# A change to a kernel

A Trainium2 kernel in raw Bass. Each change is traced through the code before it is run; then its result is given, and at the end why.

## The inputs

From the reference program:

~~~python
kernel_name = 'mk_decoder_preln_d2_seqx_r4_8694d9'
~~~

The reference program's inputs, by name, type and shape:

~~~text
x: float32 [8, 256, 256]
ctx_2048: float32 [8, 256, 512]
mask_BxS2_fk1: float32 [8, 256]
mask_BxS2_if0: int32 [8, 256]
L0_attn_Wq: float32 [256, 256]
L0_attn_Wk: float32 [256, 256]
L0_attn_Wv: float32 [256, 256]
L0_attn_Wo: float32 [256, 256]
L0_attn_bo: float32 [256]
L0_xattn_W_src: float32 [512, 512]
L0_xattn_b_src: float32 [512]
L0_xattn_W_tgt: float32 [256, 256]
L0_xattn_b_tgt: float32 [256]
L0_xattn_W_out: float32 [256, 512]
L0_xattn_b_out: float32 [256]
L0_ffn_w_router: float32 [256, 8]
L0_ffn_b_router: float32 [8]
L0_ffn_w1: float32 [8, 256, 1024]
L0_ffn_b1: float32 [8, 1024]
L0_ffn_w2: float32 [8, 1024, 256]
L0_ffn_b2: float32 [8, 256]
L1_attn_Wq: float32 [256, 256]
L1_attn_Wk: float32 [256, 256]
L1_attn_Wv: float32 [256, 256]
L1_attn_Wo: float32 [256, 256]
L1_xattn_W_in: float32 [256, 256]
L1_xattn_b_in: float32 [256]
L1_xattn_g_res: float32 [256]
L1_xattn_g_init: float32 [512]
L1_ffn_gate_w: float32 [8, 256]
L1_ffn_gate_b: float32 [8]
L1_ffn_expert_w: float32 [8, 256, 256]
L1_ffn_expert_b: float32 [8, 256]
~~~

## The kernel

This version passes the check below. Parts that the changes do not touch are left out, as marked.

~~~python
from contextlib import ExitStack
import concourse.bass as bass
from concourse import mybir
F32 = mybir.dt.float32
BF16 = mybir.dt.bfloat16
I32 = mybir.dt.int32
U32 = mybir.dt.uint32
ALU = mybir.AluOpType
ACT = mybir.ActivationFunctionType
X = mybir.AxisListType.X
P = 128
NB = 8
S = 256
TB = S // P
D = 256
# ... lines 16 to 21 left out
F = 1024
FT = F // P
XH, XD = 8, 32
RH, RD = 16, 16
# ... lines 26 to 33 left out
        self.sem, self.per = sem, per
# ... lines 35 to 37 left out
class HalfSignal:
    def __init__(self, sems, per, first=0):
        self.sems, self.per, self.first = sems, per, first
    def __call__(self, b, j=None):
        i, h = b
        return self.sems[h], i * self.per + (self.first + (self.per if j is None else j))
class OwnSignal:
    def __init__(self, sem, per):
        self.sem, self.per = sem, per
# ... lines 47 to 50 left out
        self.sems, self.per = sems, per
# ... lines 52 to 55 left out
        for sem, count in [(s.sem, 2 * s.per)] if isinstance(s, OwnSignal) else [(x, s.per) for x in s.sems]:
# ... lines 57 to 61 left out
def decoder(nc, a):
    with ExitStack() as ctx:
        def sb(name, shape, dt=F32):
            return ctx.enter_context(nc.sbuf_tensor(name, shape, dt))
        def sem(name):
            return ctx.enter_context(nc.semaphore(name))
        g = {}
        bank = [[ctx.enter_context(nc.psum_tensor(f"bank{h}{k}", [P, 512], F32)) for k in range(4)]
                for h in range(2)]
# ... lines 71 to 77 left out
        for name, shape in (("qkv_w", [P, DT, 768]), ("attn_out_w", [P, DT, D]), ("win_w", [P, DT, D]),
                            ("gate_w", [P, DT, NE]), ("rope_cos", [P, TB, 512]), ("rope_sin", [P, TB, 512]),
                            ("b_in", [P, D]), ("gate_b", [P, NE]), ("g_res", [P, DT]),
# ... lines 81 to 83 left out
        for name, per, first in (("sent", 64, 32), ("p_in", 32, 0), ("got_in", 64, 0)):
            g[name] = HalfSignal([sem(f"{name}{h}") for h in range(2)], per, first)
# ... lines 86 to 101 left out
def norm_stats(dve, x, stats, mv, var, got, b, scale_add=(1.0, LN_EPS)):
    h = b[1]
    for t in range(TB):
        dve.bn_stats(stats[h][:, t, :], x(t)).then_inc(got["stats"].sem, 1)
    for t in range(TB):
        dve.wait_ge(*got["stats"](b, t + 1))
        dve.bn_aggr(mv[h][:, t, :], stats[h][:, t, :]).then_inc(got["mv"].sem, 1)
    dve.wait_ge(*got["mv"](b))
    dve.tensor_scalar(var[h][:, :], mv[h][:, :, 1], *scale_add, ALU.mult, ALU.add).then_inc(got["var"].sem, 1)
def norm_apply(dve, x, xn, mv, rstd, got, b):
    h = b[1]
    dve.wait_ge(*got["rstd"](b))
    for t in range(TB):
        dve.tensor_scalar(xn[h][:, t, :], x(t), mv[h][:, t, 0:1], rstd[h][:, t:t + 1],
                          ALU.subtract, ALU.mult).then_inc(got["xn"].sem, 1)
# ... lines 117 to 121 left out
def layer0(nc, a, g, used):
    with ExitStack() as ctx:
# ... lines 124 to 127 left out
        def sem(name):
            used.append(ctx.enter_context(nc.semaphore(name)))
            return used[-1]
        def sig(name, per):
            return Signal(sem(name), per)
        def turns(name, per):
            return HalfSignal([sem(f"{name}{h}") for h in range(2)], per)
# ... lines 135 to 146 left out
        bank, x_all = g["bank"], g["x_all"]
# ... lines 148 to 161 left out
        before = sb("before", [P, P])
# ... lines 163 to 165 left out
        mhalf = sb("mhalf", [P, TB])
# ... lines 167 to 203 left out
        s_const, s_x, s_cast = sem("layer0_constants_loaded"), sem("x_loaded"), sem("constants_cast")
        s_zero, s_set = sem("zeros_set"), sem("memsets_done")
        src_in = HalfSignal([sem(f"src_loaded{h}") for h in range(2)], 48)
# ... lines 207 to 232 left out
        def load(eng, out, src_ap, s, bc=False):
            eng.dma_start(out, src_ap.partition_broadcast(P) if bc else src_ap).then_inc(s, 16)
# ... lines 235 to 245 left out
        layer1_loads = [
# ... lines 247 to 251 left out
            (g["b_in"][:, :], a["L1_xattn_b_in"].partition_broadcast(P)), (g["gate_b"][:, :], a["L1_ffn_gate_b"].partition_broadcast(P)),
# ... lines 253 to 260 left out
        def _(sp):
            def load_src(n, h):
                sp.dma_start(src[h][:, :, :], a["ctxT"][bass.ds(n * DC, DC), :].rearrange("(c p) s -> p c s", p=P)).then_inc(src_in.sems[h], 16)
                sp.dma_start(mask_row[h][:, :], a["mask"][bass.ds(n * S, S)].partition_broadcast(P)).then_inc(src_in.sems[h], 16)
                sp.dma_start(mask_col[h][:, :], a["maskC"][:, bass.ds(n * TB, TB)]).then_inc(src_in.sems[h], 16)
            sp.dma_start(x_all[:, 0:4, :], x_tiles[:, 0:4, :]).then_inc(s_x, 16)
            for out, src_ap in const_loads[:8]:
                sp.dma_start(out, src_ap).then_inc(s_const, 16)
            for h in range(2):
                load_src(h, h)
            with sp.Fori(0, PAIRS - 1) as i:
                for h in range(2):
                    sp.wait_ge(*xq_r((i, h)))
                    sp.wait_ge(*xv_r((i, h)))
                    sp.wait_ge(*mb_r((i, h)))
                    load_src(i * 2 + (h + 2), h)
        @block.gpsimd
        def _(pool):
            pool.memset(zeros[:, :], 0.0).then_inc(s_zero, 1)
            pool.memset(mhalf[:, :], -0.5).then_inc(s_set, 1)
            pool.memset(onesb[:, :], 1.0).then_inc(s_set, 1)
            pool.memset(carry[:, :], 0.0).then_inc(s_set, 1)
            pool.iota(expert_ids[:, :, :], [[0, 4], [1, NE]], base=0, channel_multiplier=0,
                      allow_small_or_imprecise_dtypes=True).then_inc(s_set, 1)
            pool.wait_ge(s_zero, 1)
# ... lines 286 to 288 left out
            pool.wait_ge(s_set, 4)
            pool.wait_ge(s_const, n_const)
            pool.wait_ge(s_x, 64)
            def power(N, b):
                pool.wait_ge(*N["var"](b))
                pool.tensor_tensor(rstd[b[1]][:, :], var[b[1]][:, :], mhalf[:, :], ALU.pow).then_inc(N["rstd"].sem, 1)
            with pool.Fori(0, PAIRS) as i:
                B = [(i, 0), (i, 1)]
                for b in B:
                    power(N1, b)
                for b in B:
                    x = x_all[:, bass.ds(tile_of(b), TB), :]
                    pool.wait_ge(*N1["xn"](b))
                    pool.tensor_tensor(idle[:, 2 * 0 + b[1]:2 * 0 + b[1] + 1], mhalf[:, 0:1], mhalf[:, 0:1], ALU.add).then_inc(idle_r.sem, 1)
                    pool.tensor_tensor(x, x, lin_b[:, :].unsqueeze(1).broadcast_to([P, TB, D]), ALU.add).then_inc(xb1.sem, 1)
                for b in B:
                    power(N2, b)
                for b in B:
# ... lines 307 to 309 left out
                    for t in range(TB):
                        pool.tensor_tensor(xv[h][:, t, :], vb[h][:, t, :], mask_col[h][:, t:t + 1].broadcast_to([P, D]),
                                           ALU.mult).then_inc(xv_r.sem, 1)
                for b in B:
                    x = x_all[:, bass.ds(tile_of(b), TB), :]
                    pool.wait_ge(*N2["xn"](b))
                    pool.tensor_tensor(idle[:, 2 * 1 + b[1]:2 * 1 + b[1] + 1], mhalf[:, 0:1], mhalf[:, 0:1], ALU.add).then_inc(idle_r.sem, 1)
                    pool.tensor_tensor(x, x, out_b[:, :].unsqueeze(1).broadcast_to([P, TB, D]), ALU.add).then_inc(xb2.sem, 1)
                for b in B:
                    power(N3, b)
                for b in B:
                    h = b[1]
                    pool.wait_ge(*slot_r(b))
                    pool.wait_ge(sent.sems[0], sent.first)
                    pool.wait_ge(sent.sems[1], sent.first)
                    pool.tensor_tensor(idle[:, 2 * 2 + b[1]:2 * 2 + b[1] + 1], mhalf[:, 0:1], mhalf[:, 0:1], ALU.add).then_inc(idle_r.sem, 1)
# ... lines 326 to 335 left out
        def _(act):
            for q in range(1, 4):
                act.dma_start(x_all[:, 4 * q:4 * q + 4, :], x_tiles[:, 4 * q:4 * q + 4, :]).then_inc(s_x, 16)
            for out, src_ap in const_loads[8:]:
                act.dma_start(out, src_ap).then_inc(s_const, 16)
            act.wait_ge(s_const, n_const)
            act.activation(identb[:, :], identf[:, :], ACT.Copy).then_inc(s_cast, 1)
            act.activation(beforeb[:, :], before[:, :], ACT.Copy).then_inc(s_cast, 1)
            for out, src_ap in layer1_loads:
                act.dma_start(out, src_ap).then_inc(g["s_l1"], 16)
            def evac(out, psum, waits, done):
                for w in waits:
                    act.wait_ge(*w)
                act.activation(out, psum, ACT.Copy).then_inc(done, 1)
# ... lines 350 to 396 left out
        def _(pe):
            pe.wait_ge(s_const, n_const)
            pe.wait_ge(s_cast, 2)
            pe.wait_ge(s_set, 4)
            with pe.Fori(0, PAIRS) as i:
# ... lines 402 to 506 left out
                def values(b, ch):
# ... lines 508 to 512 left out
                    for j, s in [(j, s) for first in (0, 1) for s in range(TB) for j in (first, first + 2)]:
# ... lines 514 to 561 left out
        def _(dve):
            dve.wait_ge(s_x, 64)
            dve.wait_ge(s_const, n_const)
            dve.wait_ge(s_set, 4)
            with dve.Fori(0, PAIRS) as i:
# ... lines 567 to 602 left out
                for b in B:
# ... lines 604 to 607 left out
                    for t in range(TB):
                        dve.scalar_tensor_tensor(xt(b)(t), bank[h][1][:, t * D:(t + 1) * D], qrec[h][:, t:t + 1], xt(b)(t),
                                                 ALU.mult, ALU.add).then_inc(x1.sem, 1)
# ... lines 611 to 615 left out
                for b in B:
                    h = b[1]
                    dve.wait_ge(*xk_psum(b))
                    for c in range(DT):
                        dve.scalar_tensor_tensor(xk[h][:, c, :], bank[h][0][:, c * S:(c + 1) * S], key_b[:, c:c + 1], mask_row[h][:, :],
                                                 ALU.add, ALU.mult).then_inc(xk_r.sem, 1)
                    dve.wait_ge(*xv_psum(b))
                    dve.tensor_tensor(vb[h][:, :, :], bank[h][3][:, :].rearrange("p (t d) -> p t d", t=TB),
                                      val_b[:, :].unsqueeze(1).broadcast_to([P, TB, D]), ALU.add).then_inc(vb_r.sem, 1)
                for b in B:
                    h = b[1]
                    dve.wait_ge(*xq_psum(b))
                    for c in range(DT):
                        dve.scalar_tensor_tensor(xq[h][:, c, :], bank[h][1][:, c * S:(c + 1) * S], tgt_b[:, c:c + 1], mask_row[h][:, :],
                                                 ALU.add, ALU.mult).then_inc(xq_r.sem, 1)
# ... lines 631 to 657 left out
                for b in B:
# ... lines 659 to 662 left out
                    dve.tensor_tensor(x, bank[h][1][:, :].rearrange("p (t d) -> p t d", t=TB), x, ALU.add).then_inc(x2.sem, TB)
# ... lines 664 to 669 left out
                for b in B:
                    h = b[1]
                    dve.wait_ge(*lg_psum(b))
                    dve.tensor_tensor(logit[h][:, :, :], bank[h][2][:, 0:TB * NE].rearrange("p (t e) -> p t e", t=TB),
                                      router_b[:, :].unsqueeze(1).broadcast_to([P, TB, NE]), ALU.add).then_inc(lg_r.sem, 1)
# ... lines 675 to 689 left out
                    dve.tensor_tensor(ohb[h][:, :, :], oneh[h][:, :, 0, :], oneh[h][:, :, 1, :], ALU.add).then_inc(ohb_r.sem, 1)
                for b in B:
                    h = b[1]
                    dve.wait_ge(*cnt_psum(b))
                    dve.tensor_tensor(taken[h][:, :, :], bank[h][3][:, 0:TB * NE].rearrange("p (t e) -> p t e", t=TB),
                                      carry[:, :].unsqueeze(1).broadcast_to([P, TB, NE]), ALU.add).then_inc(taken_r.sem, 1)
                    dve.wait_ge(*taken_r(b))
                    dve.tensor_tensor(carry[:, :], carry[:, :], bank[h][3][:, 2 * NE:3 * NE], ALU.add).then_inc(carry_r.sem, 1)
                    for t in range(TB):
                        dve.tensor_tensor(posm[h][:, t, :, :], oneh[h][:, t, :, :], taken[h][:, t, :].unsqueeze(1).broadcast_to([P, 2, NE]),
                                          ALU.mult).then_inc(posm_r.sem, 1)
                    dve.wait_ge(*posm_r(b))
                    dve.tensor_reduce(pos[h][:, :, :], posm[h][:, :, :, :], X, ALU.add).then_inc(pos_r.sem, 1)
# ... lines 703 to 708 left out
                    dve.scalar_tensor_tensor(rowf[h][:, :, :], topf[h][:, :, :], float(CAP), posc[h][:, :, :], ALU.mult, ALU.add).then_inc(route_r.sem, 1)
                    dve.wait_ge(*route_r(b, 4))
                    dve.tensor_tensor(slotf[h][:, :, :], rowf[h][:, :, :], over[h][:, :, :], ALU.add).then_inc(route_r.sem, 1)
# ... lines 712 to 718 left out
                    dve.tensor_tensor(wk[h][:, :, :], wk[h][:, :, :], ws[h][:, :].unsqueeze(2).broadcast_to([P, TB, 2]), ALU.mult).then_inc(wgt_r.sem, 1)
                    dve.wait_ge(*wgt_r(b, 3))
                    dve.tensor_reduce(ws[h][:, :], wk[h][:, :, :], X, ALU.add).then_inc(wgt_r.sem, 1)
# ... lines 722 to 726 left out
                    dve.tensor_tensor(g["choice_w"][:, bass.ds(tile_of(b), TB), :], wk[h][:, :, :],
                                      ws[h][:, :].unsqueeze(2).broadcast_to([P, TB, 2]), ALU.mult).then_inc(route_r.sem, 1)
                finish(dve, dve_own)
def experts(nc, a, g, used):
    with ExitStack() as ctx:
# ... lines 732 to 735 left out
        def sem(name):
            used.append(ctx.enter_context(nc.semaphore(name)))
            return used[-1]
        def sig(name, per):
            return Signal(sem(name), per)
        def turns(name, per):
            return HalfSignal([sem(f"{name}{h}") for h in range(2)], per)
        bank, identf = g["bank"], g["identf"]
        w1, w2 = sb2("w1", [P, DT, F]), sb2("w2", [P, FT, D])
        b1, b2 = sb2("b1", [P, FT]), sb2("b2", [P, D])
        rows, rowsT = sb2("rows", [P, len(SLOTS), D]), sb2("rowsT", [P, DT, CAP])
        hid, outr = sb2("hid", [P, FT, CAP]), sb2("outr", [P, len(SLOTS), D])
        decayT, upto = sb("decayT", [P, TB, S]), sb("upto", [P, TB, S])
        uptob, ones = sb("uptob", [P, TB, S], BF16), sb("ones", [P, P])
        place, zero = sb("place", [P, TB]), sb("zero", [P, S])
        g_init, mhalf = sb("g_init", [P, D]), sb("mhalf_m", [P, TB])
        lens = sb2("lens", [P, S], I32)
        patch, square = sb2("patch", [P, TB, DC]), sb2("square", [P, TB, DC])
        lensf, ends, wrap = sb2("lensf", [P, S]), sb2("ends", [P, S]), sb2("wrap", [P, S])
        hit, hits = sb2("hit", [P, TB, S]), sb2("hits", [P, TB])
        edge = sb2("edge", [P, TB, P], BF16)
        plug, pick = sb2("plug", [P, S]), sb2("pick", [P, TB, S])
# ... lines 758 to 764 stand in the diff
        h_psum, h_r = turns("hidden_psum", FT), turns("hidden_r", FT)
        o_psum, o_r = sig("expert_out_psum", 3), sig("expert_out_r", 3)
# ... lines 767 to 784 stand in the diff
                done = out_sent.sems[h]
                sp.dma_start(expert_rows[bass.ds(n * CAP, 2 * P), :].rearrange("(t p) d -> p t d", p=P), outr[h][:, 0:2, :]).then_inc(done, 16)
# ... lines 787 to 798 stand in the diff
            for h in range(2):
                sp.wait_ge(*out_sent((PAIRS - 1, h)))
        @block.gpsimd
        def _(pool):
            pool.memset(mhalf[:, :], -0.5).then_inc(s_set, 1)
            pool.memset(zero[:, :], 0.0).then_inc(s_set, 1)
            pool.memset(ones[:, :], 1.0).then_inc(s_set, 1)
            pool.iota(place[:, :], [[P, TB]], base=0, channel_multiplier=1, allow_small_or_imprecise_dtypes=True).then_inc(s_set, 1)
            def load(n, h):
                pool.dma_start(lens[h][:, :], a["patch_lens"][bass.ds(n * S, S)].partition_broadcast(P)).then_inc(p_in.sems[h], 16)
                pool.dma_start(patch[h][:, :, :], a["ctx"][bass.ds(n * S, S), :].rearrange("(t p) d -> p t d", p=P)).then_inc(p_in.sems[h], 16)
            for h in range(2):
                load(h, h)
            pool.wait_ge(s_set, 4)
            def power(b):
                pool.wait_ge(*ms_r(b))
                pool.tensor_tensor(rrms[b[1]][:, :], msq[b[1]][:, :], mhalf[:, :], ALU.pow).then_inc(rr_r.sem, 1)
            with pool.Fori(0, PAIRS - 1) as i:
                B = [(i, 0), (i, 1)]
                for b in B:
                    power(b)
                for b in B:
# ... lines 821 to 823 left out
                    load(i * 2 + (b[1] + 2), b[1])
            for h in range(2):
                power((PAIRS - 1, h))
        @block.scalar
        def _(act):
            KT = "(c p) n -> p c n"
            act.dma_start(decayT[:, :, :], a["c_decayT"].rearrange(KT, p=P)).then_inc(s_const, 16)
            act.dma_start(upto[:, :, :], a["c_upto"].rearrange(KT, p=P)).then_inc(s_const, 16)
            act.dma_start(g_init[:, :], a["L1_xattn_g_init"][0:D].partition_broadcast(P)).then_inc(s_const, 16)
            act.wait_ge(s_const, n_const)
            act.activation(uptob[:, :, :], upto[:, :, :], ACT.Copy).then_inc(s_cast, 1)
            with act.Fori(0, PAIRS) as i:
# ... lines 836 to 840 left out
                        act.activation(square[h][:, t, :], patch[h][:, t, :], ACT.Square, accum_out=ssum[h][:, t:t + 1]).then_inc(sq_r.sem, 1)
                for j in range(FT):
                    for b in B:
                        h = b[1]
                        act.wait_ge(*h_psum(b, j + 1))
                        act.activation(hid[h][:, j, :], bank[h][j % 4][:, 0:CAP], ACT.Gelu, bias=b1[h][:, j:j + 1]).then_inc(h_r.sems[h], 1)
                for b in B:
                    act.wait_ge(*st_psum(b))
                    act.activation(state[b[1]][:, :, :].rearrange("p t d -> p (t d)"), bank[b[1]][3][:, :], ACT.Copy).then_inc(st_r.sem, 1)
        @block.tensor
        def _(pe):
            pe.wait_ge(s_cast, 1)
            with pe.Fori(0, PAIRS) as i:
# ... lines 854 to 876 stand in the diff
                        for c in range(DT):
                            last = pe.matmul(bank[h][j % 4][:, 0:CAP], w1[h][:, c, j * P:(j + 1) * P], rowsT[h][:, c, :],
                                             start=(c == 0), stop=(c == DT - 1))
                        last.then_inc(h_psum.sems[h], 1)
                for b in B:
                    h = b[1]
                    pe.wait_ge(*u_r(b))
                    pe.wait_ge(*h_r(b))
                    for t in range(TB):
                        for q in range(t + 1):
                            last = pe.matmul(bank[h][3][:, t * D:(t + 1) * D], decayT[:, q, t * P:(t + 1) * P], u[h][:, q, :],
                                             start=(q == 0), stop=(q == t))
                    last.then_inc(st_psum.sem, 1)
# ... lines 890 to 895 stand in the diff
                        last.then_inc(o_psum.sem, 1)
                for b in B:
                    h = b[1]
                    pe.wait_ge(*st_r(b))
                    pe.wait_ge(*pick_r(b))
                    for t in range(TB):
                        for q in range(TB):
                            last = pe.matmul(bank[h][3][:, t * D:(t + 1) * D], pick[h][:, q, t * P:(t + 1) * P], state[h][:, q, :],
# ... lines 904 to 910 stand in the diff
            dve.wait_ge(s_set, 4)
            dve.wait_ge(g["s_l1"], g["n_l1"])
            with dve.Fori(0, PAIRS) as i:
                B = [(i, 0), (i, 1)]
                for b in B:
                    h = b[1]
                    dve.wait_ge(*rt_psum(b))
                    for c in range(DT):
                        dve.tensor_copy(rowsT[h][:, c, :], bank[h][c][:, 0:CAP]).then_inc(rt_r.sem, 1)
                for b in B:
                    h = b[1]
                    dve.wait_ge(*p_in(b))
                    dve.tensor_copy(lensf[h][:, :], lens[h][:, :]).then_inc(ends_r.sem, 1)
                    dve.wait_ge(*ends_r(b, 1))
                    dve.tensor_tensor_scan(ends[h][:, :], lensf[h][:, :], zero[:, :], -1.0, ALU.add, ALU.add).then_inc(ends_r.sem, 1)
# ... lines 926 to 928 left out
                    dve.tensor_tensor(ends[h][:, :], ends[h][:, :], wrap[h][:, :], ALU.add).then_inc(ends_r.sem, 1)
# ... lines 930 to 933 left out
                    dve.tensor_reduce(hits[h][:, :], hit[h][:, :, :], X, ALU.max).then_inc(edge_r.sem, 1)
                    dve.wait_ge(*edge_r(b, 1))
                    for t in range(TB):
                        dve.tensor_scalar(edge[h][:, t, :], ones[:, :], hits[h][:, t:t + 1], None, ALU.mult).then_inc(edge_r.sem, 1)
                for b in B:
                    h = b[1]
                    dve.wait_ge(*sq_r(b))
                    dve.tensor_scalar(msq[h][:, :], ssum[h][:, :], 1.0 / DC, 1e-5, ALU.mult, ALU.add).then_inc(ms_r.sem, 1)
                for b in B:
                    h = b[1]
                    dve.wait_ge(*cs_psum(b))
                    dve.tensor_scalar(plug[h][:, :], bank[h][3][:, 0:S], -1.0, 0.0, ALU.add, ALU.max).then_inc(plug_r.sem, 1)
# ... lines 946 to 949 left out
                    h = b[1]
                    dve.wait_ge(*rr_r(b))
                    for t in range(TB):
                        dve.scalar_tensor_tensor(u[h][:, t, :], patch[h][:, t, 0:D], rrms[h][:, t:t + 1], g_init[:, :],
                                                 ALU.mult, ALU.mult).then_inc(u_r.sem, 1)
                for b in B:
                    h = b[1]
                    dve.wait_ge(*out_sent(b, 0))
                    for t, (s0, n) in enumerate(SLOTS):
                        dve.wait_ge(*o_psum(b, t + 1))
                        dve.tensor_tensor(outr[h][0:n, t, :], bank[h][t][0:n, 0:D], b2[h][0:n, :], ALU.add).then_inc(o_r.sem, 1)
                for b in B:
# ... lines 962 to 968 stand in the diff
            return ctx.enter_context(nc.sbuf_tensor(name, shape, dt))
        def sb2(name, shape, dt=F32):
            return [sb(f"{name}{h}", shape, dt) for h in range(2)]
        def sem(name):
            used.append(ctx.enter_context(nc.semaphore(name)))
            return used[-1]
        def sig(name, per):
            return Signal(sem(name), per)
        def turns(name, per):
            return HalfSignal([sem(f"{name}{h}") for h in range(2)], per)
        dve_own, early_own = [], []
        idle_r, idle_gr = OwnSignal(sem("pool_idle_b"), 1), OwnSignal(sem("pool_idle_gather"), 1)
# ... lines 981 to 993 left out
        bank, x_all, identf, identb = g["bank"], g["x_all"], g["identf"], g["identb"]
# ... lines 995 to 999 left out
        mhalf = sb("mhalf_b", [P, TB])
        rows_i, wts = sb2("rows_i", [P, TB * 2], U32), sb2("wts", [P, TB, 2])
        got = sb2("got", [P, TB * 2, D])
# ... lines 1003 to 1006 left out
        shared = sb2("shared", [P, 2 * (W1 + W0)])
        roped = [shared[h][:, 0:TB * 2 * RH * 32].rearrange("p (t a c) -> p t a c", t=TB, a=2 * RH) for h in range(2)]
        vals = sb2("vals", [P, TB, RH, 32])
        qkT = sb2("qkT", [P, NG, 2, S])
        top1, top2 = sb2("top1", [P, NT, 8]), sb2("top2", [P, NT, 8])
        nmax = sb2("nmax_b", [P, NT])
        rest, keptT = [x[:, 0:W1 + W0] for x in shared], [x[:, W1 + W0:2 * (W1 + W0)] for x in shared]
        exps, kept = sb2("exps", [P, W1 + W0]), sb2("kept", [P, W1 + W0])
        att, attr, attn = sb2("att", [P, TB, RH, RD + 1]), sb2("attr", [P, TB, RH]), xn
        attT = sb2("attT", [P, DT * S])
        outT = [attT[h][:, 0:S] for h in range(2)]
        idle, idle_v = sb("idle", [P, 4]), sb("idle_v", [P, 2 * NG])
        pooled, pooledb = sb2("pooled", [P, DT]), sb2("pooledb", [P, DT, P])
        ones = sb("ones_b", [P, P])
        gl, gtop, ngt = sb2("gl", [P, NE]), sb2("gtop", [P, 8]), sb2("ngt", [P, 1])
        ge, gates, gsum = sb2("ge", [P, NE]), sb2("gates", [P, NE]), sb2("gsum", [P, 1])
        NH = 3
# ... lines 1024 to 1030 stand in the diff
        N4, N5, N6 = norm_signals("n4", early), norm_signals("n5"), norm_signals("n6")
        qk_psum, v_psum, qk_r, v_r = sig("qk_psum", TB), sig("v_psum", 1), sig("qk_r", TB), sig("v_r", TB)
        rope_a, rope_r = own("rope_parts", TB * 3), sig("roped_r", TB)
        qkT_psum, qkT_r = sig("qkT_psum", NG), sig("qkT_r", NG)
        sc_psum = turns("scores_b_psum", NG)
        top1_r, nmax_r = own_turns("top1_r", NG * NT), turns("nmax_b_r", NG)
        rest_r, top2_r = own_turns("rest_r", NG * NT), own_turns("top2_r", NG * NT)
        exp_r = turns("exps_r", NG)
        kept_r = turns("kept_r", NG)
        kT_psum, kT_r = turns("keptT_psum", NG * 3), turns("keptT_r", NG * 3)
        oT_psum, oT_r, av_psum, av_r = turns("outT_psum", NG), turns("outT_r", NG), turns("att_psum", NG), turns("att_r", NG)
        den_r, attn_r = own("att_recip", 1), sig("attn_r", 1)
        aT_psum, aT_r, ao_psum, x4 = sig("attT_psum", 1), sig("attT_r", 1), sig("att_out_psum", 1), own("x4_ready", 1)
# ... lines 1044 to 1047 left out
        f_psum, y_r = sig("final_psum", 1), HalfSignal([sem(f"y_r{h}") for h in range(2)], 1, 1)
        y_out = HalfSignal([sem(f"y_stored{h}") for h in range(2)], 16, 1)
        EXPERTS = [(0, 0), (1, 0), (2, 0)] + [x for e in range(3, NE) for x in ((e - 3, 1), (e, 0))] + [(e, 1) for e in range(NE - 3, NE)]
        block = ctx.enter_context(nc.Block())
        @block.sync
        def _(sp):
            sp.dma_start(causal[:, :], a["c_causal"]).then_inc(s_const, 16)
            for h in range(2):
                sp.sem_inc(y_out.sems[h], y_out.first)
                sp.sem_inc(y_r.sems[h], y_r.first)
            with sp.Fori(0, PAIRS) as i:
                for b in [(i, 0), (i, 1)]:
                    h = b[1]
                    sp.wait_ge(*y_r(b))
                    sp.dma_start(a["out"][bass.ds((i * 2 + h) * S, S), :].rearrange("(t p) d -> p t d", p=P), y[h][:, :, :]).then_inc(y_out.sems[h], 16)
            for h in range(2):
# ... lines 1064 to 1081 stand in the diff
                pool.tensor_tensor(idle[:, h:h + 1], mhalf[:, 0:1], mhalf[:, 0:1], ALU.add).then_inc(idle_gr.sem, 1)
                for k in range(2 * TB):
                    pool.indirect_dma_start(
# ... lines 1085 to 1090 stand in the diff
                    for b in after:
                        gather(b)
                for b in B:
                    power(var, rstd, N5["var"](b), N5["rstd"].sem, b)
                    x = x_all[:, bass.ds(tile_of(b), TB), :]
                    pool.wait_ge(*N5["xn"](b))
                    pool.tensor_tensor(idle[:, 2 + b[1]:3 + b[1]], mhalf[:, 0:1], mhalf[:, 0:1], ALU.add).then_inc(idle_r.sem, 1)
                    pool.tensor_tensor(x, x, g["depool_all"][:, bass.ds(tile_of(b), TB), :], ALU.add).then_inc(xd.sem, 1)
                for b in B:
                    power(var, rstd, N6["var"](b), N6["rstd"].sem, b)
                finish(pool, [idle_r])
                if not last_turn:
# ... lines 1103 to 1110 stand in the diff
            with pool.Fori(0, PAIRS - 1) as i:
                body(i, False)
            body(PAIRS - 1, True)
        @block.scalar
# ... lines 1115 to 1121 stand in the diff
                act.activation(out, psum, ACT.Copy, **kw).then_inc(done, 1)
            def body(i):
                B = [(i, 0), (i, 1)]
                for b in B:
                    h = b[1]
                    act.wait_ge(*N4["xt"](b))
                    for c in range(DT):
                        copy(xnT[h][:, c * S:(c + 1) * S], bank[h][0][:, c * S:(c + 1) * S], N4["xts"].sem)
                for b in B:
                    h = b[1]
                    for t in range(TB):
                        copy(qk[h][:, t, :], bank[h][2 + t][:, :], qk_r.sem, qk_psum(b, t + 1))
                for b in B:
                    h = b[1]
                    act.wait_ge(*v_psum(b))
                    for t in range(TB):
                        copy(vals[h][:, t, :, 0:RD], bank[h][1][:, t * D:(t + 1) * D].rearrange("p (a c) -> p a c", c=RD), v_r.sem)
# ... lines 1139 to 1144 left out
                def heads_out(b, gr):
                    h = b[1]
                    copy(att[h][:, :, gr:RH:NG, :], bank[h][3][:, S:2 * S].rearrange("p (t a c) -> p t a c", t=TB, a=GH)[:, :, :, 0:RD + 1],
                         av_r.sems[h], av_psum(b, gr + 1))
                steps = [(b, gr) for gr in range(NG) for b in B]
                for n_step, (b, gr) in enumerate(steps):
# ... lines 1151 to 1154 left out
                    for k, (o, n) in enumerate(SPAN):
# ... lines 1156 to 1158 left out
                        last = act.activation(exps[h][:, o:o + n], src, ACT.Exp, bias=nmax[h][:, k:k + 1], scale=RD ** -0.5)
# ... lines 1160 to 1184 left out
                    if e == 0:
                        act.wait_ge(*ngt_r(b))
                        act.activation(ge[h][:, :], gl[h][:, :], ACT.Exp, bias=ngt[h][:, 0:1]).then_inc(ge_r.sem, 1)
                    act.wait_ge(*e_psum(b, e + 1))
                    if e >= NH:
                        act.wait_ge(*acc_r(b, e - NH + 1))
                    for o in range(DT):
                        last = act.activation(hid[h][e % NH][:, o * S:(o + 1) * S], bank[h][e % 3][:, o * S:(o + 1) * S], ACT.Gelu,
                                              bias=g["expert_b"][:, e, o:o + 1])
                    last.then_inc(e_r.sems[h], 1)
            with act.Fori(0, PAIRS - 1) as i:
                body(i)
            body(PAIRS - 1)
# ... lines 1198 to 1204 stand in the diff
            def body(i, last_turn):
                B, after = [(i, 0), (i, 1)], [(i + 1, 0), (i + 1, 1)]
                def scores(b, gr):
                    h = b[1]
                    r0 = 32 * gr
                    if gr == 0:
                        pe.wait_ge(*qkT_r(b))
                    else:
                        pe.wait_ge(*kT_r(b, 3 * gr))
                    for k, (o, n) in enumerate(SPAN):
                        q, t = k % GH, 1 if k < GH else 0
                        out = bank[h][o // 512][:, o % 512:o % 512 + n]
                        pe.matmul(out, qkT[h][r0:r0 + RD, q, 0, t * P:(t + 1) * P], qkT[h][r0:r0 + RD, q, 1, 0:n], start=True, stop=False)
# ... lines 1218 to 1247 left out
                def weighted(b, gr):
# ... lines 1249 to 1252 left out
                    for s in range(TB):
                        for j in range(GH):
                            last = pe.matmul(bank[h][3][32 * j:32 * j + 32, s * P:S], vals[h][:, s, j * NG + gr, :],
# ... lines 1256 to 1343 left out
                        turn_rows(after[0])
                    expert(B[h], e)
                    if e == 0:
                        gate_logits(B[h])
                turn_back(B[0])
                if not last_turn:
                    pe.wait_ge(*e_r(B[1]))
                    turn_rows(after[1])
                turn_back(B[1])
            for h in range(2):
                turn_rows((0, h))
            with pe.Fori(0, PAIRS - 1) as i:
                body(i, False)
# ... lines 1357 to 1363 stand in the diff
                h = b[1]
                dve.tensor_copy(rows_i[h][:, :].rearrange("p (t k) -> p t k", k=2), g["choice_row"][:, bass.ds(tile_of(b), TB), :]).then_inc(idx_r.sem, 1)
                dve.tensor_copy(wts[h][:, :, :], g["choice_w"][:, bass.ds(tile_of(b), TB), :]).then_inc(wts_r.sem, 1)
            def combine(b):
                h = b[1]
                dve.wait_ge(*wts_r(b))
                dve.wait_ge(*got_in(b))
                for k in range(2):
                    for t in range(TB):
                        if k:
                            dve.wait_ge(*comb(b, t + 1))
                        dve.scalar_tensor_tensor(xt(b)(t), got[h][:, 2 * t + k, :], wts[h][:, t, k:k + 1], xt(b)(t),
                                                 ALU.mult, ALU.add).then_inc(comb.sem, 1)
# ... lines 1377 to 1379 left out
            def body(i, last_turn):
                B, after = [(i, 0), (i, 1)], [(i + 1, 0), (i + 1, 1)]
                for b in B:
                    h = b[1]
                    for t in range(TB):
# ... lines 1385 to 1387 left out
                        heads = roped[h][:, t, :, 0:RD]
# ... lines 1389 to 1391 left out
                        dve.tensor_tensor(heads, qk[h][:, t, :].rearrange("p (a c) -> p a c", c=RD),
                                          g["rope_cos"][:, t, :].rearrange("p (a c) -> p a c", c=RD), ALU.mult).then_inc(rope_a.sem, 1)
                        dve.wait_ge(*rope_a(b, 3 * t + 3))
                        dve.tensor_tensor(heads, heads, turned[h][:, t, :].rearrange("p (a c) -> p a c", c=RD), ALU.add).then_inc(rope_r.sem, 1)
# ... lines 1396 to 1398 left out
                for gr in range(NG):
                    for b in B:
# ... lines 1401 to 1406 left out
                        dve.tensor_scalar(nmax[h][:, :], top1[h][:, :, 0], -RD ** -0.5, None, ALU.mult).then_inc(nmax_r.sems[h], 1)
# ... lines 1408 to 1418 left out
                def attention_rows(b):
                    h = b[1]
                    dve.wait_ge(*av_r(b))
                    dve.reciprocal(attr[h][:, :, :], att[h][:, :, :, RD]).then_inc(den_r.sem, 1)
                    dve.wait_ge(*den_r(b))
                    dve.tensor_tensor(attn[h][:, :, :].rearrange("p t (a c) -> p t a c", c=RD), att[h][:, :, :, 0:RD],
                                      attr[h][:, :, :].unsqueeze(3).broadcast_to([P, TB, RH, RD]), ALU.mult).then_inc(attn_r.sem, 1)
                def after_attention(b):
# ... lines 1427 to 1429 left out
                    dve.tensor_tensor(x, bank[h][1][:, :].rearrange("p (t d) -> p t d", t=TB), x, ALU.add).then_inc(x4.sem, 1)
                    dve.wait_ge(*x4(b))
                    norm_stats(dve, xt(b), stats, mv, var, N5, b, (1.0 + RMS_EPS, RMS_EPS * LN_EPS))
                def after_patches(b):
# ... lines 1434 to 1437 left out
                    dve.tensor_tensor(x, bank[h][1][:, :].rearrange("p (t d) -> p t d", t=TB), x, ALU.add).then_inc(x5.sem, 1)
                    dve.wait_ge(*x5(b))
                    norm_stats(dve, xt(b), stats, mv, var, N6, b)
                def pooled_rows(b):
                    h = b[1]
                    dve.wait_ge(*N6["xts"](b))
                    for c in range(DT):
                        dve.tensor_scalar(pooledb[h][:, c, :], ones[:, :], pooled[h][:, c:c + 1], 1.0 / S, ALU.mult, ALU.mult).then_inc(pb_r.sem, 1)
                def gate(b):
                    h = b[1]
                    dve.wait_ge(*gl_psum(b))
                    dve.tensor_tensor(gl[h][:, :], bank[h][3][:, 0:NE], g["gate_b"][:, :], ALU.add).then_inc(gl_r.sem, 1)
# ... lines 1450 to 1456 left out
                    dve.tensor_reduce(gsum[h][:, :], gates[h][:, :], X, ALU.add).then_inc(gm_r.sem, 1)
# ... lines 1458 to 1461 left out
                def output(b):
# ... lines 1463 to 1465 left out
                    dve.tensor_tensor(y[h][:, :, :], bank[h][3][:, :].rearrange("p (t d) -> p t d", t=TB), x_all[:, bass.ds(tile_of(b), TB), :],
                                      ALU.add).then_inc(y_r.sems[h], 1)
# ... lines 1468 to 1480 left out
                for n, (e, h) in enumerate(EXPERTS):
# ... lines 1482 to 1488 left out
                    else:
                        dve.wait_ge(*acc_r(b, e))
                        dve.scalar_tensor_tensor(acc[h][:, :], hid[h][e % NH][:, :], gates[h][:, e:e + 1], acc[h][:, :], ALU.mult, ALU.add).then_inc(acc_r.sems[h], 1)
                    if not last_turn:
                        if n in (4, 6):
                            combine(after[n // 2 - 2])
                        if n in (8, 9):
                            first_stats(after[n - 8])
                        if n in (10, 11):
                            norm_apply(dve, xt(after[n - 10]), xn, mv, rstd, N4, after[n - 10])
                for b in B:
                    output(b)
                finish(dve, dve_own)
                if not last_turn:
                    finish(dve, early_own)
            for h in range(2):
# ... lines 1505 to 1510 stand in the diff
                norm_apply(dve, xt((0, h)), xn, mv, rstd, N4, (0, h))
            finish(dve, early_own)
            with dve.Fori(0, PAIRS - 1) as i:
                body(i, False)
            body(PAIRS - 1, True)
def constants():
    import numpy as np
    n = np.arange(1, RD // 2 + 1, dtype=np.float64)
    t = 10.0 + 6.0 * n
    for _ in range(60):
        f = t / (2 * np.pi) * np.log(t / (2 * np.pi * np.e)) - (n - 0.875)
        t = t - f / (np.log(t / (2 * np.pi)) / (2 * np.pi))
# ... lines 1523 to 1527 left out
    K = RD // 2
# ... lines 1529 to 1537 left out
    c_cos = np.concatenate([np.tile(qc.reshape(S, RD), (1, RH)), np.tile(kc.reshape(S, RD), (1, RH))], 1).astype(np.float32)
    c_sin = np.concatenate([np.tile(qs.reshape(S, RD), (1, RH)), np.tile(ks.reshape(S, RD), (1, RH))], 1).astype(np.float32)
    logp = np.float32(-0.001)
    dt = -np.log(-np.expm1(logp))
    decay, first = float(np.exp(-dt)), float(np.exp(logp))
    i, j = np.arange(S)[:, None], np.arange(S)[None, :]
    gap = np.where(j >= i, j - i, 0)
    c_decayT = np.where(j >= i, first * decay ** gap, 0.0)
# ... lines 1546 to 1554 left out
def kernel(**inputs):
# ... lines 1556 to 1560 left out
    arrays = {
# ... lines 1562 to 1569 left out
        "L0_ffn_b1C": v["L0_ffn_b1"].reshape(NE, FT, P).transpose(0, 2, 1).reshape(NE * P, FT),
# ... lines 1571 to 1591 left out
~~~

## The check

Each version is built for the chip and then run in the instruction-level simulator with its race detector on. The run must end, and the outputs must be finite and agree with the reference within bounds. A version can fail by a data race, a semaphore race, a deadlock, NaN or inf, wrong values, a read of memory that it has not written, or a refusal by the build. The simulator fills memory that was never written with NaN and refuses most reads of bytes that still belong to an earlier tile.

## Change 1, to the kernel above

~~~diff
--- before.py
+++ after.py
@@ -758,7 +758,8 @@
         ssum, msq, rrms = sb2("ssum", [P, TB]), sb2("msq", [P, TB]), sb2("rrms", [P, TB])
         u, state = sb2("u", [P, TB, D]), sb2("state", [P, TB, D])
         s_const, s_set, s_cast = sem("experts_constants_loaded"), sem("m_memsets_done"), sem("m_cast")
-        w_in = HalfSignal([sem(f"expert_loaded{h}") for h in range(2)], 96)
+        w1_in = HalfSignal([sem(f"rows_and_w1_loaded{h}") for h in range(2)], 64)
+        w2_in = HalfSignal([sem(f"w2_loaded{h}") for h in range(2)], 32)
         p_in = g["p_in"]
         out_sent = HalfSignal([sem(f"expert_rows_stored{h}") for h in range(2)], 32, 1)
         rt_psum, rt_r = sig("rowsT_psum", 1), sig("rowsT_r", DT)
@@ -767,18 +768,22 @@
         sq_r, ms_r, rr_r, u_r = sig("square_r", TB), sig("msq_r", 1), sig("rrms_r", 1), sig("u_r", TB)
         ends_r, hit_r, edge_r = sig("ends_r", 4), sig("hit_r", TB), sig("edge_r", TB + 1)
         cs_psum, plug_r, pick_r = sig("edge_count_psum", 1), sig("plug_r", 1), sig("pick_r", TB)
-        st_psum, st_r, dp_psum, dp_r = sig("state_psum", 1), sig("state_r", 1), sig("depool_psum", 1), sig("depool_r", 1)
+        st_psum, st_r, dp_psum = sig("state_psum", 1), sig("state_r", 1), sig("depool_psum", 1)
+        dp_done = HalfSignal([sem(f"depool_r{h}") for h in range(2)], 1, 1)
         n_const = 16 * 3
+        EDGE_J = 5
         block = ctx.enter_context(nc.Block())
         slots, expert_rows = g["slots"], g["expert_rows"]
         @block.sync
         def _(sp):
-            def load(n, h):
-                got = w_in.sems[h]
+            def load_first(n, h):
+                got = w1_in.sems[h]
                 sp.dma_start(rows[h][:, 0:2, :], slots[bass.ds(n * CAP, 2 * P), :].rearrange("(t p) d -> p t d", p=P)).then_inc(got, 16)
                 sp.dma_start(rows[h][0:CAP - 2 * P, 2, :], slots[bass.ds(n * CAP + 2 * P, CAP - 2 * P), :]).then_inc(got, 16)
                 sp.dma_start(w1[h][:, :, :], a["L0_ffn_w1"][bass.ds(n * D, D), :].rearrange("(c p) f -> p c f", p=P)).then_inc(got, 16)
                 sp.dma_start(b1[h][:, :], a["L0_ffn_b1C"][bass.ds(n * P, P), :]).then_inc(got, 16)
+            def load_second(n, h):
+                got = w2_in.sems[h]
                 sp.dma_start(b2[h][:, :], a["L0_ffn_b2"][bass.ds(n * D, D)].partition_broadcast(P)).then_inc(got, 16)
                 sp.dma_start(w2[h][:, :, :], a["L0_ffn_w2"][bass.ds(n * F, F), :].rearrange("(c p) d -> p c d", p=P)).then_inc(got, 16)
             def store(n, h):
@@ -787,12 +792,18 @@
                 sp.dma_start(expert_rows[bass.ds(n * CAP + 2 * P, CAP - 2 * P), :], outr[h][0:CAP - 2 * P, 2, :]).then_inc(done, 16)
             for h in range(2):
                 sp.sem_inc(out_sent.sems[h], out_sent.first)
-                load(h, h)
+                sp.sem_inc(dp_done.sems[h], dp_done.first)
+                load_first(h, h)
+            for h in range(2):
+                load_second(h, h)
             with sp.Fori(0, PAIRS - 1) as i:
+                for h in range(2):
+                    sp.wait_ge(*h_r((i, h)))
+                    load_first(i * 2 + (h + 2), h)
                 for h in range(2):
                     sp.wait_ge(*o_r((i, h)))
                     store(i * 2 + h, h)
-                    load(i * 2 + (h + 2), h)
+                    load_second(i * 2 + (h + 2), h)
             for h in range(2):
                 sp.wait_ge(*o_r((PAIRS - 1, h)))
                 store(NE - 2 + h, h)
@@ -854,23 +865,27 @@
                 B = [(i, 0), (i, 1)]
                 for b in B:
                     h = b[1]
-                    pe.wait_ge(*w_in(b))
+                    pe.wait_ge(*w1_in(b))
                     for c in range(DT):
                         for t, (s0, n) in enumerate(SLOTS):
                             last = pe.transpose(bank[h][c][:, s0:s0 + n], rows[h][0:n, t, c * P:(c + 1) * P], identf[0:n, 0:n])
                     last.then_inc(rt_psum.sem, 1)
-                for b in B:
-                    h = b[1]
-                    pe.wait_ge(*edge_r(b))
-                    for t in range(TB):
-                        last = pe.matmul(bank[h][3][:, 0:S], edge[h][:, t, :], uptob[:, t, :], start=(t == 0), stop=(t == TB - 1))
-                    last.then_inc(cs_psum.sem, 1)
                 for j in range(FT):
+                    if j == EDGE_J:
+                        for b in B:
+                            h = b[1]
+                            pe.wait_ge(*edge_r(b))
+                            pe.wait_ge(*h_r(b, 4))
+                            for t in range(TB):
+                                last = pe.matmul(bank[h][3][:, 0:S], edge[h][:, t, :], uptob[:, t, :], start=(t == 0), stop=(t == TB - 1))
+                            last.then_inc(cs_psum.sem, 1)
                     for b in B:
                         h = b[1]
                         if j == 0:
                             pe.wait_ge(*rt_r(b))
                         if j == 3:
+                            pe.wait_ge(*dp_done(b, 0))
+                        if j == FT - 1:
                             pe.wait_ge(*plug_r(b))
                         if j >= 4:
                             pe.wait_ge(*h_r(b, j - 3))
@@ -890,6 +905,8 @@
                 for b in B:
                     h = b[1]
                     for t, (s0, n) in enumerate(SLOTS):
+                        if t == 0:
+                            pe.wait_ge(*w2_in(b))
                         for j in range(FT):
                             last = pe.matmul(bank[h][t][0:n, 0:D], hid[h][:, j, s0:s0 + n], w2[h][:, j, :],
                                              start=(j == 0), stop=(j == FT - 1))
@@ -904,7 +921,7 @@
                                              start=(q == 0), stop=(q == TB - 1))
                     last.then_inc(dp_psum.sem, 1)
                 for b in B:
-                    pe.wait_ge(*dp_r(b))
+                    pe.wait_ge(*o_r(b))
         @block.vector
         def _(dve):
             dve.wait_ge(s_const, n_const)
@@ -962,7 +979,7 @@
                     h = b[1]
                     dve.wait_ge(*dp_psum(b))
                     dve.tensor_tensor(g["depool_all"][:, bass.ds(tile_of(b), TB), :], bank[h][3][:, :].rearrange("p (t d) -> p t d", t=TB),
-                                      g["b_in"][:, :].unsqueeze(1).broadcast_to([P, TB, D]), ALU.add).then_inc(dp_r.sem, 1)
+                                      g["b_in"][:, :].unsqueeze(1).broadcast_to([P, TB, D]), ALU.add).then_inc(dp_done.sems[h], 1)
 def layer1(nc, a, g, used):
     with ExitStack() as ctx:
         def sb(name, shape, dt=F32):
@@ -1024,7 +1041,7 @@
         hid = [[sb(f"hid_b{h}{k}", [P, 512])[:, :] for k in range(NH - 1)] + [turned[h][:, 1, :]] for h in range(2)]
         acc, y = [turned[h][:, 0, :] for h in range(2)], sb2("y", [P, TB, D])
         idle_vr = own("dve_idle", NG)
-        s_zero, s_set, s_const, s_cast = sem("pads_zeroed"), sem("b_memsets_done"), sem("causal_loaded"), sem("causal_cast")
+        s_half, s_zero, s_set, s_const, s_cast = sem("minus_half_set"), sem("pads_zeroed"), sem("b_memsets_done"), sem("causal_loaded"), sem("causal_cast")
         idx_r, wts_r = sig("rows_i_r", 1), early("wts_r", 1)
         got_in = g["got_in"]
         comb = early("combined", 2 * TB)
@@ -1064,18 +1081,8 @@
                 sp.wait_ge(*y_out((PAIRS - 1, h)))
         @block.gpsimd
         def _(pool):
-            pool.memset(mhalf[:, :], -0.5).then_inc(s_set, 1)
-            pool.memset(ones[:, :], 1.0).then_inc(s_set, 1)
-            for h in range(2):
-                pool.memset(shared[h][:, :], 0.0).then_inc(s_set, 1)
-                pool.memset(vals[h][:, :, :, RD:32], 0.0).then_inc(s_zero, 1)
-            pool.wait_ge(s_zero, 2)
-            for h in range(2):
-                pool.memset(vals[h][:, :, :, RD], 1.0).then_inc(s_set, 1)
-            pool.wait_ge(s_set, 6)
-            def power(v, out, waits, done, b):
-                pool.wait_ge(*waits)
-                pool.tensor_tensor(out[b[1]][:, :], v[b[1]][:, :], mhalf[:, :], ALU.pow).then_inc(done, 1)
+            pool.memset(mhalf[:, :], -0.5).then_inc(s_half, 1)
+            pool.wait_ge(s_half, 1)
             def gather(b):
                 h = b[1]
                 pool.wait_ge(*idx_r(b))
@@ -1085,6 +1092,19 @@
                         out=got[h][:, k, :], out_offset=None, in_=g["expert_rows"],
                         in_offset=bass.IndirectOffsetOnAxis(ap=rows_i[h][:, k:k + 1], axis=0),
                         bounds_check=NE * CAP - 1, oob_is_err=False).then_inc(got_in.sems[h], 16)
+            for h in range(2):
+                gather((0, h))
+            pool.memset(ones[:, :], 1.0).then_inc(s_set, 1)
+            for h in range(2):
+                pool.memset(shared[h][:, :], 0.0).then_inc(s_set, 1)
+                pool.memset(vals[h][:, :, :, RD:32], 0.0).then_inc(s_zero, 1)
+            pool.wait_ge(s_zero, 2)
+            for h in range(2):
+                pool.memset(vals[h][:, :, :, RD], 1.0).then_inc(s_set, 1)
+            pool.wait_ge(s_set, 5)
+            def power(v, out, waits, done, b):
+                pool.wait_ge(*waits)
+                pool.tensor_tensor(out[b[1]][:, :], v[b[1]][:, :], mhalf[:, :], ALU.pow).then_inc(done, 1)
             def body(i, last_turn):
                 B, after = [(i, 0), (i, 1)], [(i + 1, 0), (i + 1, 1)]
                 if not last_turn:
@@ -1103,8 +1123,6 @@
                     for b in after:
                         power(var, rstd, N4["var"](b), N4["rstd"].sem, b)
                     finish(pool, [idle_gr])
-            for h in range(2):
-                gather((0, h))
             for h in range(2):
                 power(var, rstd, N4["var"]((0, h)), N4["rstd"].sem, (0, h))
             finish(pool, [idle_gr])
@@ -1115,7 +1133,7 @@
         def _(act):
             act.wait_ge(s_const, 16)
             act.activation(causalb[:, :], causal[:, :], ACT.Copy).then_inc(s_cast, 1)
-            act.wait_ge(s_set, 6)
+            act.wait_ge(s_set, 5)
             def copy(out, psum, done, *waits, **kw):
                 for w in waits:
                     act.wait_ge(*w)
@@ -1198,7 +1216,7 @@
         @block.tensor
         def _(pe):
             pe.wait_ge(s_cast, 1)
-            pe.wait_ge(s_set, 6)
+            pe.wait_ge(s_set, 5)
             def turn_rows(b):
                 pe.wait_ge(*N4["xn"](b))
                 transpose_rows(pe, bank[b[1]][0], xn[b[1]], identf).then_inc(N4["xt"].sem, 1)
@@ -1357,7 +1375,6 @@
             body(PAIRS - 1, True)
         @block.vector
         def _(dve):
-            dve.wait_ge(s_set, 6)
             def xt(b):
                 return lambda t: x_all[:, bass.ds(tile_of(b) + t, 1), :].rearrange("p a d -> p (a d)")
             def choices(b):
@@ -1505,6 +1522,7 @@
                 choices((0, h))
             for h in range(2):
                 combine((0, h))
+            dve.wait_ge(s_set, 5)
             for h in range(2):
                 first_stats((0, h))
             for h in range(2):
~~~

### Trace

1. The hunks, in order.
 - Experts signals: `w_in` (96) becomes `w1_in` (64) and `w2_in` (32), each a pair of semaphores.
 - `dp_r` becomes `dp_done`, a `HalfSignal` with per 1, first 1. `EDGE_J = 5` is added.
 - SP: `load` splits into `load_first` (rows, w1, b1) and `load_second` (b2, w2). `load_first` is gated by `h_r`, `load_second` by `o_r`. `dp_done` gets an initial `sem_inc`.
 - PE: waits on `w1_in`. The edge matmul into `bank[h][3]` moves from before the j loop to j = 5. The `plug_r` wait moves from j = 3 to j = 7, and j = 3 waits on `dp_done(b, 0)`.
 - PE: `w2_in` wait before the expert output. The wait at the end of the trip becomes `o_r`.
 - DVE: depool increments `dp_done.sems[h]`.
 - Layer 1: new `s_half`. Pool gathers run before the memsets, `s_set` drops from 6 to 5, and DVE's wait moves after `combine`.

2. Counts of the split loads. `load_first` issues four DMAs of 16, so 64. `load_second` issues two, so 32. `HalfSignal` returns `i*per + first + per`: `w1_in` asks for 64 at i = 0, 128 at i = 1, and 64·PAIRS on the last trip. SP issues one load before the loop and PAIRS-1 inside it, PAIRS in total. Can an increment of load i+1 fill in for load i? `load_first` for i+1 is issued after `sp.wait_ge(*h_r((i, h)))`, which needs gelu results of PE matmuls issued after PE passed `w1_in(i)`. `load_second` follows `o_r((i, h))`, which follows `o_psum`, after `w2_in(i)`. The Trainium skill's DMA page warns of two DMAs sharing a semaphore. Here every wait asks for the full total of all DMAs issued so far, so the count is sound.

3. Overwrites by the earlier load. Does `load_first(i+1)` hit live `rows`, `w1` or `b1`? `h_r((i,h))` is `i*8 + 8`, so all eight gelus of that half are done. Each waited on `h_psum`, so the w1 matmuls are complete. The `rows` transposes precede them through `rt_psum`, `rowsT` and `rt_r`. `b1` is read only by those gelus. For `b2`, DVE reads it in the add that increments `o_r`, and `w2` is read by matmuls before `o_psum`. `outr` is still guarded by `out_sent(b, 0)`. Closed.

4. First readers. ACT reads `b1` after `h_psum`, which lies behind PE's `w1_in`. DVE reads `b2` after `o_psum(b, t+1)`, behind PE's `w2_in(b)` at t = 0. Both chains are transitive.

5. Bank 3 through one trip. Trip i: j = 3 writes `bank[h][3][:, 0:CAP]` and ACT evacuates it as the fourth `h_r`. At j = 5 PE waits `h_r(b, 4)`, so that read is over, then runs the edge group with `start=(t == 0)`. No other group is open in that bank, so clearing `has_written` harms none. DVE reads `bank[h][3][:, 0:S]` after `cs_psum` and increments `plug_r`. At j = 7 (7 % 4 = 3) PE waits `plug_r(b)` and also `h_r(b, 4)`. The state matmul follows `h_r(b)` with all eight gelus done. ACT evacuates it, `st_r` comes before the depool matmul, and DVE's depool reads it. Meanwhile PE at j = 5 and j = 6 writes banks 1 and 2, not the bank DVE reads. Every handover in bank 3 has a wait.

6. Bank 3 across trips. `dp_done(b, 0)` gives `i + 1`. At i = 0 it asks for 1, met by SP's `sem_inc`. At i = 1 it asks for 2, which needs DVE's depool of trip 0; the last trip asks for PAIRS. Could DVE's increment arrive before SP's and meet the first wait? DVE's depool of trip 0 depends on `dp_psum`, issued after PE passed that wait, so no. The first bank 3 write of a trip is now j = 3, behind this wait; the transposes touch banks 0 and 1 only (`bank[h][c]`, DT = D/P = 2).

7. Banks 0 to 2 across trips. PE now ends the trip with `o_r(b)`, meaning DVE's three adds out of banks 0, 1 and 2 are done. The next transposes write banks 0 and 1, and j = 2 writes bank 2. Covered.

8. Is there a cycle? DVE's order is rowsT, edges, msq, plug, u, output, depool. DVE at plug waits for `cs_psum`, which PE issues at j = 5 after `edge_r` (earlier on DVE) and `h_r(b, 4)`. ACT reaches j = 3 for both halves without plug, and its squares come before the hidden loop. PE at j = 7 waits for plug, already enabled. SP in the loop waits `h_r` for both halves and then `o_r`; the `w2` of trip i was issued before that trip's loop body, so the output is not starved. No cycle.

9. SBUF reuse under the delayed edge step. `edge[h]` is rewritten on trip i+1 after DVE itself waited `cs_psum` of trip i. `pick[h]`, `u[h]` and `state[h]` are rewritten after depool of trip i through `dp_psum` or PE's in-order matmuls. Pool's reload of `lens` and `patch` has waits in lines left out; it does not touch `edge`.

10. Exit of the experts block. PE no longer waits for the last depool. Can layer 1's Pool read `depool_all` early, or a clear of `dp_done` overtake it? Pool's add there sits after `pool.wait_ge(*N5["xn"](b))`, which follows many DVE instructions with their own completions, and the Trainium skill calls the VectorE queue strict FIFO. The semaphore clearing between blocks is in lines left out, so that part stays a small residue. The blocks are closed per layer by `nc.Block()`.

11. Layer 1 Pool. `mhalf` is set under `s_half`, and Pool waits for 1 before `gather`'s idle add reads it. `power` reads it later on the same engine. `gather` reads `rows_i` behind `idx_r(b)` and `expert_rows`, whose stores SP awaited through `out_sent((PAIRS - 1, h))`. The two idle increments still precede `finish(pool, [idle_gr])`, which asks for 2·per = 2.

12. `s_set` now has ones 1, `shared` 2 and `vals` 2, total 5; all four waits say 5. DVE before its wait runs `choices` (`rows_i`, `wts`) and `combine` (`got`, `wts`, `x_all`), none of them a memset buffer. Does Pool waiting on `idx_r` block on DVE? DVE's former `s_set` wait at the start would have deadlocked, but it is removed; `choices` needs only `choice_row` and `choice_w`. DVE then waits `got_in`, Pool goes on to the memsets, and DVE takes `s_set` before `first_stats`. PE and ACT wait for 5 without holding Pool. Closed.

13. Weighing. The riskiest new access is the edge matmul at j = 5 into bank 3, between two hidden tiles. It is closed by `pe.wait_ge(*h_r(b, 4))` before it and `plug_r` at `j == FT - 1` after it, with `dp_done(b, 0)` at j = 3 across trips. The moved gather is closed by the removal of DVE's early `s_set` wait. The residue is the unawaited last depool at the block's end. The forecast is a pass.

Verdict before the run: it passes the check (chance of passing: 85 in 100).

### Result

The version passed the check.

## Why change 1 passed

A near version failed with a data race:

~~~text
PsumBankConflict: PSUM bank conflict (core 0): PE WRITE(bank00) and the earlier DVE READ(bank00) both use PSUM bank 0, partitions 0-31, and nothing orders them: the earlier instruction is DVE instruction #883 and engine PE is only synchronized with DVE instructions through #882.
Prior Instruction I-1988 : DVE TensorTensor wait:S[expert_out_psum]>=R[DVE_tmp_1931] out=[dt.float32@outr0_set:[[768, 128], [1, 256]]] in=[dt.float32@bank00_set:[[512, 128], [1, 256]], dt.float32@b20_set:[[256, 128], [1, 256]]] op=AluOpType.add  update:S[expert_out_r]++1
[cut]
~~~

From that version to this one:

~~~diff
--- before.py
+++ after.py
@@ -921,4 +921,6 @@
                                              start=(q == 0), stop=(q == TB - 1))
                     last.then_inc(dp_psum.sem, 1)
+                for b in B:
+                    pe.wait_ge(*o_r(b))
         @block.vector
         def _(dve):
~~~

The easiest place to break is the end of the PE trip. The old `pe.wait_ge(*dp_r(b))` did two jobs. It guarded bank 3, and because DVE issues its output adds before the depool add, it also ordered PE behind DVE's reads of banks 0 to 2.

The change defers the bank 3 job to `pe.wait_ge(*dp_done(b, 0))` at `j == 3`. That is too late for banks 0 to 2: the transposes into `bank[h][c]` and the tiles j = 0, 1, 2 come first. `pe.wait_ge(*o_r(b))` at the end of the trip takes over the second job, since `o_r` is incremented by the adds that read `bank[h][t]`.

The near version lacks exactly those two lines. Its message names DVE #883, the add from `bank00` into `outr0` that updates `expert_out_r`, against a PE write of `bank00`. PE is synchronized only through #882. That is likely the last `u` product, which PE awaits by `u_r` and which stands just before the first output add. The PE write is likely the next trip's transpose; the message does not name it.

The rule is in the message: accesses by two engines to one bank and the same partitions must be ordered. The Trainium skill's PSUM page adds that hardware does not arbitrate such a collision.

The trace in hindsight. The forecast was right. Step 7 decided it: `o_r(b)` at the end of the trip means the three adds out of banks 0, 1 and 2 are done before the next transposes. Steps 5 and 6 close bank 3. Step 13 ranked the `EDGE_J` matmul as riskiest; the near run shows that the `o_r` wait also carries the result. Steps 8, 9, 10 and 11 lean in part on left-out lines: ACT's square waits, Pool's reload waits, the semaphore clearing between blocks and the body of `finish`. The pass settles step 10's residue, the unawaited last depool, for the simulator's race detector only; a chip run is not run.

To carry over. When a wait at the end of a loop trip is replaced by a later, narrower one, list every PSUM bank the old wait covered through the other engine's instruction order. Check that each bank has a wait before its first write in the next trip.
